# A change to a kernel

A Trainium2 kernel in raw Bass. Each change is traced through the code before it is run; then its result is given, and at the end why.

## The inputs

From the reference program:

~~~python
kernel_name = 'mk_prb_d1_jaxref_r8_c86ae5'
~~~

The reference program's inputs, by name, type and shape:

~~~text
L0_attn_x: float32 [1, 2048, 128]
L0_attn_ln1_g: float32 [128]
L0_attn_ln1_b: float32 [128]
L0_attn_qkv_w: float32 [128, 384]
L0_attn_qkv_b: float32 [384]
L0_attn_gate_w: float32 [128, 128]
L0_attn_gate_b: float32 [128]
L0_attn_out_w: float32 [128, 128]
L0_attn_out_b: float32 [128]
L0_attn_pos_bias: float32 [38, 16]
L0_attn_ln2_g: float32 [128]
L0_attn_ln2_b: float32 [128]
L0_attn_fc1_w: float32 [128, 512]
L0_attn_fc1_b: float32 [512]
L0_attn_fc2_w: float32 [512, 128]
L0_attn_fc2_b: float32 [128]
L0_ffn_router_weight: float32 [8, 128]
L0_ffn_router_bias: float32 [8]
L0_ffn_gate_up_proj: float32 [8, 128, 256]
L0_ffn_gate_up_bias: float32 [8, 256]
L0_ffn_down_proj: float32 [8, 128, 128]
L0_ffn_down_bias: float32 [8, 128]
~~~

## The kernel

This version passes the check below. Parts that the changes do not touch are left out, as marked.

~~~python
import concourse.bass as bass
from concourse import mybir
from contextlib import ExitStack
TOKENS, D = 2048, 128
TILES = TOKENS // 128
QUARTERS, QT = 4, 4
HEADS, HD = 16, 8
HG = HEADS // 4
WINDOW = 64
FF, EXPERTS, INNER = 512, 8, 128
FC = FF // 128
EPS = 1e-5
CLOSED = -1e30
FAR = (48, 64, 96, 128, 192)
NFAR = len(FAR)
LIMIT, ALPHA = 7.0, 1.702
STEPS = 32
C_G1, C_B1, C_G2, C_B2, C_BQ, C_BK, C_GU, C_F1 = 0, 1, 2, 3, 4, 5, 6, 22
N_COLS = C_F1 + FC
R_QKV, R_GATE, R_ROUTER, R_OUT, R_FC2 = 0, 384, 512, 520, 648
N_ROW = 776
def shifted_pieces(n, first_tile):
    a, back = n % 4, n // 4
    out = []
    if a < 4:
        out.append((a, 4, 0, back))
    if a:
        out.append((0, a, 4 - a, back + 1))
    return [(g0, g1, s0, b, max(0, b - first_tile)) for g0, g1, s0, b in out]
def build(nc, x, ident, anti, headmask, before, onehot, cols, row, far_bias, band, w_tok, w_qk_router,
          gate_up, down, down_bias, fc1, fc2, out_w, out):
    fp32, fp32r = mybir.dt.float32, mybir.dt.float32r
    ALU, ACT, AX = mybir.AluOpType, mybir.ActivationFunctionType, mybir.AxisListType
    qkv_dram = nc.dram_tensor("qkv_scratch", (128, 4, 3, TILES, 32), fp32, kind="Internal").ap()
    far_dram = nc.dram_tensor("far_scratch", (QUARTERS, 4, 4, 32, QT * 36), fp32, kind="Internal").ap()
    with ExitStack() as ctx:
        def sb(name, shape, dt=fp32):
            return ctx.enter_context(nc.sbuf_tensor(name, shape, dt))
        def sem(name):
            return ctx.enter_context(nc.semaphore(name))
# ... lines 41 to 58 left out
        cols_sb = sb("cols_sb", [128, N_COLS])
        up_bias1 = sb("up_bias1", [128, EXPERTS])
        row_sb = sb("row_sb", [128, N_ROW])
        far_bias_sb = sb("far_bias_sb", [128, NFAR, HG])
# ... lines 63 to 88 left out
        vbd = sb("vbd", [128, 2, 4 * QT, 32, 4])
        prob = sb("prob", [128, 2, 8, WINDOW])
        prob_t = sb("prob_t", [128, 2, 8, WINDOW])
        mnear = sb("mnear", [128, 2, 8])
# ... lines 93 to 104 left out
        mix_t = xf[:, 0, :]
        g_act = sb("g_act", [128, 2, 512])
        u_act = sb("u_act", [128, 2, 512])
        th_act = sb("th_act", [128, 2, 512])
        rank_a = th_act[:].rearrange("p b n -> p (b n)")
        rank_b = u_act[:].rearrange("p b n -> p (b n)")
        anti_raw = u_act[:, 0, 0:128]
        band_raw = u_act[:, 1, 0:HG * WINDOW].rearrange("p (h w) -> p h w", h=HG)
        hid = vbd[:, :, :, :, :].rearrange("p b s x j -> p b (s x j)").rearrange("p b (f n) -> p b f n", f=FC)
        bank = [ctx.enter_context(nc.psum_tensor(f"bank{i}", [128, 512], fp32)) for i in range(8)]
# ... lines 115 to 123 left out
        names = ("stats_done aggr_done sd_done dve_chain normed x_tr h_tr x_hi x_lo xf_done h_hi h_lo logits_ps "
                 "qk_ps qt_done kt_done tok_ps tok_done gate_pre gate_tanh gate_done split_done consts_done "
                 "zeroed pool_chain logit_sh logit_exp weights_done w_tr w_hi w_lo "
                 "w_hi2 db_done db_hi vbd_done qm_done sfar_done far_sh far_exp mfar_done score_ps near_max "
                 "shifted near_exp sum_done probt_done gate_ps up_ps wrep_ps g_raw u_raw g_half u_clip g_tanh "
                 "glu_done gu_done act_done acc_ps acc_done o_ps o_done lfar_done inv_done ofar_done o_tr mix1 "
                 "mix2 mix_done mix_tr mixt_done attn_ps x1_done bias_added base_done fc1_ps hid_done fc2_ps "
                 "y_done h2_tr h2_aff h2_hi h2_lo stats2 mall_done normed2 w3_zeroed down_ps o_pv").split()
        S = {n: sem(n) for n in names}
        SPLITS = ([(wtok_hi, wtok_lo, 0, 512), (wqk_hi, wqk_lo, 0, 264)]
                  + [(gu_hi, gu_lo, 512 * i, 512) for i in range(4)] + [(fc1_hi, fc1_lo, 0, 512)])
        SPLIT_SRC = [w_tok, w_qk_router] + [gate_up[:, 512 * i:512 * i + 512] for i in range(4)] + [fc1]
        N_GU = 3
        def flat2(t):
            ap = t[:]
            return ap.rearrange("p e n -> p (e n)") if len(t.shape) == 3 else ap
        FAR_SHIFT = (0, 2, 3, 4, 6)
        N_SMALL = 16 * 14
        N_MAT = 16 * 4
        with nc.Block() as block:
# ... lines 144 to 170 left out
                def keys48(q):
                    for j in range(4):
                        for half in range(2):
                            n, r0, rs0 = (1, 16, 0) if half else (2, 0, 16)
                            for g0, g1, s0, back, skip in shifted_pieces(n, QT * q):
                                for w in (1, 2):
                                    dst = kv48[32 * j + r0:32 * j + r0 + 16, q % 2, w - 1, :, :].rearrange(
                                        "p (g t) x -> p g t x", g=4)[:, g0:g1, skip:QT, :]
                                    src = by_g[s0:s0 + g1 - g0, rs0:rs0 + 16, j, w,
                                               QT * q - back + skip:QT * q - back + QT, :]
                                    sp.dma_start(dst, src.rearrange("g r t x -> r g t x")).then_inc(k48_in[q], 16)
# ... lines 182 to 222 left out
            def k48_total(q):
                return 16 * sum(4 * 2 * len(shifted_pieces(n, QT * q)) for n in (1, 2))
            @block.gpsimd
            def _(pool):
                P = nc.gpsimd
                chain = [0]
                def link(ins):
                    chain[0] += 1
                    ins.then_inc(S["pool_chain"], 1)
                    pool.wait_ge(S["pool_chain"], chain[0])
# ... lines 233 to 238 left out
                def split(s):
                    hi, lo, at, n = SPLITS[s]
                    raw = stage[:, s % 2, 0:n]
                    pool.wait_ge(stage_in[s % 2], 16 * (s // 2 + 1))
                    if s == 0:
                        qcols = raw[:, 0:384].rearrange("p (j w x) -> p j w x", j=4, w=3)[:, :, 0, :]
                        link(P.tensor_scalar(qcols, qcols, HD ** -0.5, None, ALU.mult))
                    if s == 1:
                        link(P.tensor_scalar(raw[:, 0:128], raw[:, 0:128], HD ** -0.5, None, ALU.mult))
                    link(P.tensor_copy(flat2(hi)[:, at:at + n], raw))
                    P.tensor_tensor(flat2(lo)[:, at:at + n], raw, flat2(hi)[:, at:at + n].bitcast(fp32),
                                    ALU.subtract).then_inc(S["split_done"], 1)
                split(0)
                split(1)
                pool.wait_ge(small_in, N_SMALL)
                P.tensor_scalar(cols_sb[:, C_BQ:C_BQ + 1], cols_sb[:, C_BQ:C_BQ + 1], HD ** -0.5, None, ALU.mult)
                qrow = row_sb[:, 0:384].rearrange("p (j w x) -> p j w x", j=4, w=3)[:, :, 0, :]
                P.tensor_scalar(qrow, qrow, HD ** -0.5, None, ALU.mult)
                P.tensor_scalar(up_bias1[:], cols_sb[:, C_GU:C_GU + 16].rearrange("p (e h) -> p e h", h=2)[:, :, 1],
                                1.0, None, ALU.add)
                P.tensor_copy(anti_sb[:], anti_raw)
# ... lines 260 to 268 left out
                def far_scores(q):
# ... lines 270 to 275 left out
                    for f, n in enumerate(FAR_SHIFT):
                        if f == 0:
                            last = P.tensor_tensor(pv, qv,
                                                   kv48[:, q % 2, 0, :, :].rearrange("p (g t) x -> p g t x", g=4),
                                                   ALU.mult)
                        else:
                            for g0, g1, s0, back, skip in shifted_pieces(n, QT * q):
# ... lines 283 to 285 left out
                                last = P.tensor_tensor(pv[:, g0:g1, skip:QT, :],
                                                       qv[:, g0:g1, skip:QT, :],
                                                       hg_kv[:, 0, s0:s0 + g1 - g0, t0 + skip:t0 + QT, :], ALU.mult)
                        link(last)
                        p8 = prod[:].rearrange("p (n d) -> p n d", d=HD)
# ... lines 291 to 312 left out
                def far_output(q):
# ... lines 314 to 322 left out
                    for f, n in enumerate(FAR_SHIFT):
                        pf = sfar[:, q % 2, f, :].rearrange("p (g n) -> p g n", g=4)
                        if f == 0:
# ... lines 326 to 328 left out
                            link(P.tensor_tensor(
                                o, sfar[:, q % 2, 0, :].rearrange("p (s h) -> p s h", h=HG).unsqueeze(3).to_broadcast(
                                    [128, 4 * QT, HG, HD]),
                                kv48[:, q % 2, 1, :, :].rearrange("p s (h d) -> p s h d", d=HD), ALU.mult))
                            continue
                        pieces = [p for p in shifted_pieces(n, QT * q) if p[4] < QT]
                        for g0, g1, s0, back, skip in pieces:
                            t0 = QT * q - back
                            last = P.tensor_tensor(
# ... lines 338 to 340 left out
                                hg_kv[:, 1, s0:s0 + g1 - g0, t0 + skip:t0 + QT, :].rearrange(
                                    "p g t (h d) -> p g (t h) d", d=HD), ALU.mult)
                        link(last)
                        for g0, g1, s0, back, skip in pieces:
# ... lines 345 to 354 left out
                P.tensor_tensor(x_sb[:], x_sb[:], row_sb[:, R_FC2:R_FC2 + D].unsqueeze(1).to_broadcast(
                    [128, TILES, D]), ALU.add).then_inc(S["bias_added"], 1)
                P.tensor_scalar(gate[:], gate[:], 0.5, 0.5, ALU.mult, ALU.add).then_inc(S["gate_done"], 1)
                far_scores(1)
                split(len(SPLITS) - 1)
# ... lines 360 to 371 left out
            def _(act):
                A = nc.scalar
                def col(c):
                    return cols_sb[:, c:c + 1]
                act.wait_ge(S["aggr_done"], 1)
                A.activation(sd[:, 0, :], mv[:, :, 1], ACT.Sqrt, bias=EPS).then_inc(S["sd_done"], 1)
                act.wait_ge(S["dve_chain"], 3)
                A.activation(sd[:, 1, :], rs[:, 1, :], ACT.Sqrt, bias=EPS).then_inc(S["sd_done"], 1)
                for q in range(QUARTERS):
                    ts = slice(512 * q, 512 * q + 512)
# ... lines 382 to 389 left out
                    act.wait_ge(S["qk_ps"], 2 * q + 1)
                    A.activation(qt[:, ts], bank[2][:], ACT.Identity, bias=col(C_BQ)).then_inc(S["qt_done"], 1)
                    act.wait_ge(S["qk_ps"], 2 * q + 2)
                    A.activation(kt[:, 32 + 512 * q:32 + 512 * q + 512], bank[3][:], ACT.Identity,
                                 bias=col(C_BK)).then_inc(S["kt_done"], 1)
                act.wait_ge(S["logit_sh"], 1)
                A.activation(logit[:], logit[:], ACT.Exp).then_inc(S["logit_exp"], 1)
                for q in range(QUARTERS):
                    act.wait_ge(S["gate_pre"], QT * q + QT)
                    t = slice(QT * q, QT * q + QT)
                    A.activation(gate[:, t, :], gate[:, t, :], ACT.Tanh, scale=0.5).then_inc(S["gate_tanh"], 1)
                act.wait_ge(small_in, N_SMALL)
                act.wait_ge(S["zeroed"], 1)
                A.copy(db3[0:8, :], db_raw[:])
                A.copy(db3[32:40, :], db_raw[:]).then_inc(S["db_hi"], 1)
                act.wait_ge(S["w3_zeroed"], 1)
                for q in range(QUARTERS):
                    ts = slice(512 * q, 512 * q + 512)
                    act.wait_ge(S["w_tr"], q + 1)
                    A.copy(w3[0:8, ts], bank[7][0:8, :])
                    A.copy(w3[64:72, ts], bank[7][0:8, :]).then_inc(S["w_hi"], 1)
                def v_blocks(q):
                    act.wait_ge(hg_in[q], 16 * 12)
                    if q >= 2:
                        act.wait_ge(S["o_pv"], 8 * (q - 1) + 4)
                    for j in range(4):
                        last = A.copy(vbd[32 * j:32 * j + 32, q % 2, :, :, j].rearrange("p (g t) x -> p g (t x)", g=4),
                                      hg_kv[32 * j:32 * j + 32, 1, :, QT * q:QT * q + QT, :].rearrange(
                                          "p g t x -> p g (t x)"))
                    last.then_inc(S["vbd_done"], 1)
                def near_out(c):
                    act.wait_ge(S["o_pv"], 4 * c + 4)
                    if c == 0:
                        act.wait_ge(qkv_out[QUARTERS - 1], 16)
                    if c >= 4 and c % 2 == 0:
                        act.wait_ge(S["o_tr"], c // 2 - 1)
                    A.copy(onear[:, (c // 2) % 2, 256 * (c % 2):256 * (c % 2) + 256], bank[2][:, 0:256]
                           ).then_inc(S["o_done"], 1)
                def far_weights(q):
                    act.wait_ge(S["far_sh"], q + 1)
                    A.activation(sfar[:, q % 2, :, :], sfar[:, q % 2, :, :], ACT.Exp).then_inc(S["far_exp"], 1)
                def mix_evac(q):
                    act.wait_ge(S["mix_tr"], q + 1)
                    A.copy(mix_t, bank[7][:]).then_inc(S["mixt_done"], 1)
                v_blocks(0)
                for i in range(STEPS):
                    e = i % EXPERTS
                    act.wait_ge(S["gate_ps"], i + 1)
                    if i >= 2:
                        act.wait_ge(S["glu_done"], i - 1)
                    A.activation(g_act[:, i % 2, :], bank[3][:], ACT.Identity,
                                 bias=col(C_GU + 2 * e)).then_inc(S["g_raw"], 1)
                    act.wait_ge(S["up_ps"], i + 1)
                    if i >= 2:
                        act.wait_ge(S["down_ps"], i - 1)
                    A.activation(u_act[:, i % 2, :], bank[4][:], ACT.Identity,
                                 bias=up_bias1[:, e:e + 1]).then_inc(S["u_raw"], 1)
                    act.wait_ge(S["shifted"], i + 1)
                    if i >= 2:
                        act.wait_ge(S["probt_done"], i - 1)
                    A.activation(prob[:, i % 2, :, :], prob[:, i % 2, :, :], ACT.Exp).then_inc(S["near_exp"], 1)
                    act.wait_ge(S["g_half"], i + 1)
                    A.activation(th_act[:, i % 2, :], g_act[:, i % 2, :], ACT.Tanh, scale=ALPHA).then_inc(S["g_tanh"], 1)
                    if i % 4 == 1 and i > 4:
                        near_out(i // 4 - 1)
                    if i % 8 == 1 and i > 8:
                        far_weights(i // 8 - 1)
                    if i % 8 == 5 and i // 8 < QUARTERS - 1:
                        v_blocks(i // 8 + 1)
                    if i % 8 == 6 and i > 8:
                        mix_evac(i // 8 - 1)
                near_out(7)
                far_weights(3)
                mix_evac(3)
                act.wait_ge(S["stats2"], 1)
                A.activation(sd[:, 0, :], mv[:, :, 1], ACT.Sqrt, bias=EPS).then_inc(S["sd_done"], 1)
                for q in range(QUARTERS):
                    act.wait_ge(S["h2_aff"], q + 1)
                    A.copy(xt_hi[:, 512 * q:512 * q + 512], xf[:, q % 2, :]).then_inc(S["h2_hi"], 1)
                    for f in range(FC):
                        act.wait_ge(S["fc1_ps"], FC * q + f + 1)
                        if q >= 2 and f == 0:
                            act.wait_ge(S["fc2_ps"], q - 1)
                        A.activation(hid[:, q % 2, f, :], bank[2 + f][:], ACT.Gelu,
                                     bias=col(C_F1 + f)).then_inc(S["hid_done"], 1)
            @block.vector
            def _(dve):
                V = nc.vector
                chain = [0]
                def link(ins):
                    chain[0] += 1
                    ins.then_inc(S["dve_chain"], 1)
                    dve.wait_ge(S["dve_chain"], chain[0])
                def col(c):
                    return cols_sb[:, c:c + 1]
                for t in range(TILES):
                    if t % QT == 0:
                        dve.wait_ge(x_in[t // QT], 16)
                    last = V.bn_stats(stats[:, t, :], x_sb[:, t, :])
                last.then_inc(S["stats_done"], 1)
                dve.wait_ge(S["stats_done"], 1)
                for t in range(TILES):
                    last = V.bn_aggr(mv[:, t, :], stats[:, t, :])
                last.then_inc(S["aggr_done"], 1)
                dve.wait_ge(S["sd_done"], 1)
                link(V.reciprocal(rs[:, 0, :], sd[:, 0, :]))
                link(V.tensor_tensor(rs[:, 1, :], mv[:, :, 1], rs[:, 0, :], ALU.mult))
                link(V.tensor_tensor(rs[:, 1, :], rs[:, 1, :], rs[:, 0, :], ALU.mult))
                for t in range(TILES):
                    last = V.tensor_scalar(xn0[:, t, :], x_sb[:, t, :], mv[:, t, 0:1], rs[:, 0, t:t + 1],
                                           ALU.subtract, ALU.mult)
                dve.wait_ge(S["sd_done"], 2)
                link(V.reciprocal(rs[:, 2, :], sd[:, 1, :]))
                link(V.tensor_tensor(rs[:, 3, :], rs[:, 2, :], rs[:, 0, :], ALU.mult))
                for t in range(TILES):
                    last = V.tensor_scalar(gate[:, t, :], x_sb[:, t, :], mv[:, t, 0:1], rs[:, 3, t:t + 1],
                                           ALU.subtract, ALU.mult)
                    if t % QT == QT - 1:
                        last.then_inc(S["normed"], 1)
                dve.wait_ge(small_in, N_SMALL)
                def operands(q):
                    ts = slice(512 * q, 512 * q + 512)
                    dve.wait_ge(S["h_tr"], q + 1)
                    if q >= 2:
                        dve.wait_ge(S["h_lo"], q - 1)
                    V.tensor_scalar(xf[:, q % 2, :], bank[1][:], col(C_G1), col(C_B1), ALU.mult, ALU.add
                                    ).then_inc(S["xf_done"], 1)
                    dve.wait_ge(S["x_hi"], q + 1)
# ... lines 518 to 544 left out
                link(V.tensor_tensor(logit[:], bank[6][:, 0:TILES * EXPERTS].rearrange("p (t e) -> p t e", e=EXPERTS),
                                     row_sb[:, R_ROUTER:R_ROUTER + EXPERTS].unsqueeze(1).to_broadcast(
                                         [128, TILES, EXPERTS]), ALU.add))
                link(V.tensor_reduce(logit_m[:, 0, :], logit[:], AX.X, ALU.max))
                V.tensor_tensor(logit[:], logit[:], logit_m[:, 0, :].unsqueeze(2).to_broadcast(
                    [128, TILES, EXPERTS]), ALU.subtract).then_inc(S["logit_sh"], 1)
# ... lines 551 to 557 left out
                link(V.tensor_tensor(equal, equal, before_sb[:].rearrange("p (a b) -> p a b", a=EXPERTS).unsqueeze(1)
                                     .to_broadcast([128, TILES, EXPERTS, EXPERTS]), ALU.mult))
                link(V.tensor_tensor(greater, e4t, e4, ALU.is_gt))
                link(V.tensor_tensor(equal, equal, greater, ALU.add))
# ... lines 562 to 566 left out
                link(V.tensor_scalar(rank, rank, 2.0, None, ALU.is_lt))
                link(V.tensor_tensor(rank, rank, logit[:].rearrange("p t e -> p (t e)"), ALU.mult))
                V.tensor_tensor(rank_a[:, 0:TILES * EXPERTS].rearrange("p (t e) -> p t e", e=EXPERTS),
                                rank.rearrange("p (t e) -> p t e", e=EXPERTS),
                                logit_m[:, 2, :].unsqueeze(2).to_broadcast([128, TILES, EXPERTS]), ALU.mult
                                ).then_inc(S["normed2"], 1)
                dve.wait_ge(S["db_hi"], 1)
# ... lines 574 to 580 left out
                def masked_q(c):
                    dve.wait_ge(S["qt_done"], c // 2 + 1)
                    if c >= 2:
                        dve.wait_ge(S["score_ps"], 4 * (c - 1))
                    for j in range(4):
                        last = V.tensor_scalar(qm[:, c % 2, j, :], qt[:, 256 * c:256 * c + 256],
                                               headmask_sb[:, j:j + 1], None, ALU.mult)
                    last.then_inc(S["qm_done"], 1)
                def far_max(q):
                    dve.wait_ge(S["sfar_done"], q + 1)
                    V.tensor_reduce(mfar[:, q % 2].rearrange("p g t h -> p (g t h)"),
                                    sfar[:, q % 2, :, :].rearrange("p f n -> p n f"), AX.X, ALU.max
                                    ).then_inc(S["mfar_done"], 1)
                def sums_and_transpose(i):
                    c, h = i // 4, i % 4
                    q, tl = c // 2, 2 * (c % 2)
                    dve.wait_ge(S["near_exp"], i + 1)
                    if i >= 2:
                        dve.wait_ge(S["o_pv"], i - 1)
                    V.tensor_reduce(lsum[:, q % 2, :, tl:tl + 2, h].rearrange("p g t -> p t g"),
                                    prob[:, i % 2].rearrange("p (t g) w -> p t g w", t=2), AX.X, ALU.add
                                    ).then_inc(S["sum_done"], 1)
                    V.transpose(prob_t[:, i % 2].rearrange("p s w -> p (s w)"),
                                prob[:, i % 2].rearrange("p s w -> p (s w)")).then_inc(S["probt_done"], 1)
                def expert_out(i):
                    dve.wait_ge(S["g_tanh"], i + 1)
                    V.scalar_tensor_tensor(out=th_act[:, i % 2, :], in0=th_act[:, i % 2, :], scalar=1.0,
                                           in1=g_act[:, i % 2, :], op0=ALU.add, op1=ALU.mult).then_inc(S["glu_done"], 1)
                    dve.wait_ge(S["glu_done"], i + 1)
                    V.tensor_tensor(u_act[:, i % 2, :], th_act[:, i % 2, :], u_act[:, i % 2, :], ALU.mult
                                    ).then_inc(S["gu_done"], 1)
                    dve.wait_ge(S["gu_done"], i + 1)
                    dve.wait_ge(S["wrep_ps"], i + 1)
                    V.tensor_tensor(u_act[:, i % 2, :], u_act[:, i % 2, :], bank[5][:], ALU.mult
                                    ).then_inc(S["act_done"], 1)
                def acc_out(q):
                    dve.wait_ge(S["down_ps"], EXPERTS * (q + 1))
                    t = slice(QT * q, QT * q + QT)
                    if q == 0:
                        dve.wait_ge(S["bias_added"], 1)
                    V.tensor_tensor(x_sb[:, t, :], x_sb[:, t, :], bank[6][:].rearrange("p (t c) -> p t c", c=D),
                                    ALU.add).then_inc(S["acc_done"], 1)
                def far_sum(q):
                    dve.wait_ge(S["far_exp"], q + 1)
                    if q >= 2:
                        dve.wait_ge(far_out[q - 2], 64)
                    dve.wait_ge(S["sum_done"], 8 * q + 8)
                    link(V.tensor_reduce(lfar[:, q % 2, :], sfar[:, q % 2, :, :].rearrange("p f n -> p n f"),
                                         AX.X, ALU.add))
                    link(V.tensor_tensor(lfar[:, q % 2, :], lfar[:, q % 2, :],
                                         lsum[:, q % 2].rearrange("p g t h -> p (g t h)"), ALU.add))
                    if q == 0:
                        dve.wait_ge(S["zeroed"], 1)
                    V.reciprocal(ofar[:, q % 2, :, 32:36], lfar[:, q % 2, :].rearrange("p (s h) -> p s h", h=HG)
                                 ).then_inc(S["inv_done"], 1)
                def mix_heads(q):
                    t = slice(QT * q, QT * q + QT)
                    dve.wait_ge(far_in[q], 16)
                    dve.wait_ge(S["o_tr"], q + 1)
                    if q >= 1:
                        dve.wait_ge(S["mix_tr"], q)
                    if q == 0:
                        dve.wait_ge(S["gate_done"], 1)
                    V.tensor_tensor(mix, bank[7][:].rearrange("p (t x j) -> p t x j", t=QT, j=4),
                                    ofar_tok[:, :, :, 0:32].rearrange("p j t x -> p t x j"), ALU.add
                                    ).then_inc(S["mix1"], 1)
                    dve.wait_ge(S["mix1"], q + 1)
                    for tt in range(QT):
                        last = V.tensor_tensor(
                            mix[:, tt].rearrange("p (h d) j -> p h d j", d=HD),
                            mix[:, tt].rearrange("p (h d) j -> p h d j", d=HD),
                            ofar_tok[:, :, tt, 32:36].rearrange("p j h -> p h j").unsqueeze(2).to_broadcast(
                                [128, HG, HD, 4]), ALU.mult)
                    last.then_inc(S["mix2"], 1)
                    dve.wait_ge(S["mix2"], q + 1)
                    V.tensor_tensor(mix.rearrange("p t x j -> p t (x j)"), mix.rearrange("p t x j -> p t (x j)"),
                                    gate[:, t, :], ALU.mult).then_inc(S["mix_done"], 1)
                def residual(q):
                    t = slice(QT * q, QT * q + QT)
                    dve.wait_ge(S["attn_ps"], q + 1)
                    V.tensor_tensor(xn0[:, t, :], xn0[:, t, :], bank[7][:].rearrange("p (t c) -> p t c", c=D),
                                    ALU.add).then_inc(S["x1_done"], 1)
                    dve.wait_ge(S["x1_done"], q + 1)
                    for tt in range(QT * q, QT * q + QT):
                        last = V.bn_stats(stats[:, tt, :], xn0[:, tt, :])
                    last.then_inc(S["stats_done"], 1)
                masked_q(0)
                far_max(0)
                for i in range(STEPS):
                    c, h = i // 4, i % 4
                    q, tl = c // 2, 2 * (c % 2)
                    dve.wait_ge(S["score_ps"], i + 1)
                    V.tensor_reduce(mnear[:, i % 2, :], bank[i % 2][:].rearrange("p (s w) -> p s w", w=WINDOW),
                                    AX.X, ALU.max).then_inc(S["near_max"], 1)
                    dve.wait_ge(S["near_max"], i + 1)
                    if i % 8 == 0:
                        dve.wait_ge(S["mfar_done"], q + 1)
                        if q >= 2:
                            dve.wait_ge(S["far_sh"], q - 1)
                    mv_ = mall[:, q % 2, :, tl:tl + 2, h].rearrange("p g t -> p t g")
                    V.tensor_tensor(mv_, mnear[:, i % 2, :].rearrange("p (t g) -> p t g", t=2),
                                    mfar[:, q % 2, :, tl:tl + 2, h].rearrange("p g t -> p t g"), ALU.max
                                    ).then_inc(S["mall_done"], 1)
                    dve.wait_ge(S["mall_done"], i + 1)
                    if i >= 2:
                        dve.wait_ge(S["near_exp"], i - 1)
                    V.tensor_tensor(prob[:, i % 2].rearrange("p (t g) w -> p t g w", t=2),
                                    bank[i % 2][:].rearrange("p (t g w) -> p t g w", t=2, w=WINDOW),
                                    mv_.unsqueeze(3).to_broadcast([128, 2, 4, WINDOW]), ALU.subtract
                                    ).then_inc(S["shifted"], 1)
                    dve.wait_ge(S["g_raw"], i + 1)
                    V.tensor_scalar(g_act[:, i % 2, :], g_act[:, i % 2, :], LIMIT, 0.5, ALU.min, ALU.mult
                                    ).then_inc(S["g_half"], 1)
                    dve.wait_ge(S["u_raw"], i + 1)
                    V.tensor_scalar(u_act[:, i % 2, :], u_act[:, i % 2, :], 1.0 - LIMIT, 1.0 + LIMIT, ALU.max, ALU.min
                                    ).then_inc(S["u_clip"], 1)
                    if i >= 1:
                        sums_and_transpose(i - 1)
                        expert_out(i - 1)
                    if h == 1 and c + 1 < 8:
                        masked_q(c + 1)
                    if i % 8 == 1 and i > 8:
                        acc_out(q - 1)
                    if i % 8 == 2 and i > 8:
                        far_sum(q - 1)
                    if i % 8 == 5 and q + 1 < QUARTERS:
                        far_max(q + 1)
                    if i % 8 == 5 and q >= 1:
                        mix_heads(q - 1)
                    if i % 8 == 7 and q >= 1:
                        residual(q - 1)
                sums_and_transpose(STEPS - 1)
                expert_out(STEPS - 1)
                acc_out(3)
                far_sum(3)
                mix_heads(3)
                residual(3)
                dve.wait_ge(S["stats_done"], 1 + QUARTERS)
                for t in range(TILES):
                    last = V.bn_aggr(mv[:, t, :], stats[:, t, :])
                last.then_inc(S["stats2"], 1)
                dve.wait_ge(S["sd_done"], 3)
                link(V.reciprocal(rs[:, 0, :], sd[:, 0, :]))
                for q in range(QUARTERS):
                    for t in range(QT * q, QT * q + QT):
                        last = V.tensor_scalar(gate[:, t, :], xn0[:, t, :], mv[:, t, 0:1], rs[:, 0, t:t + 1],
                                               ALU.subtract, ALU.mult)
                    last.then_inc(S["normed"], 1)
                def ffn_operands(q):
                    ts = slice(512 * q, 512 * q + 512)
                    dve.wait_ge(S["h2_tr"], q + 1)
                    if q >= 2:
                        dve.wait_ge(S["h2_lo"], q - 1)
                    V.tensor_scalar(xf[:, q % 2, :], bank[q % 2][:], col(C_G2), col(C_B2), ALU.mult, ALU.add
                                    ).then_inc(S["h2_aff"], 1)
                    dve.wait_ge(S["h2_hi"], q + 1)
                    V.tensor_tensor(xt_lo[:, ts], xf[:, q % 2, :], xt_hi[:, ts].bitcast(fp32), ALU.subtract
                                    ).then_inc(S["h2_lo"], 1)
                def ffn_out(q):
                    t = slice(QT * q, QT * q + QT)
                    dve.wait_ge(S["fc2_ps"], q + 1)
                    dve.wait_ge(S["base_done"], q + 1)
                    V.tensor_tensor(x_sb[:, t, :], x_sb[:, t, :], bank[6 + q % 2][:].rearrange("p (t c) -> p t c", c=D),
                                    ALU.add).then_inc(S["y_done"], 1)
                ffn_operands(0)
                for q in range(1, QUARTERS):
                    ffn_operands(q)
                    ffn_out(q - 1)
                ffn_out(3)
            @block.tensor
            def _(pe):
                E = nc.tensor
                def three(out_ap, w_hi, w_lo, m_hi, m_lo, start=True):
                    E.matmul(out_ap, w_hi, m_hi, start=start, stop=False)
                    E.matmul(out_ap, w_lo, m_hi, start=False, stop=False)
                    return E.matmul(out_ap, w_hi, m_lo, start=False, stop=True)
                def transposes(q):
                    pe.wait_ge(S["normed"], q + 1)
                    if q >= 1:
                        pe.wait_ge(S["x_lo"], q)
                        pe.wait_ge(S["xf_done"], q)
                    for tt in range(QT):
                        last = E.transpose(bank[0][:, 128 * tt:128 * tt + 128], xn0[:, QT * q + tt, :], ident_sb[:])
                    last.then_inc(S["x_tr"], 1)
                    for tt in range(QT):
                        last = E.transpose(bank[1][:, 128 * tt:128 * tt + 128], gate[:, QT * q + tt, :], ident_sb[:])
                    last.then_inc(S["h_tr"], 1)
# ... lines 768 to 799 left out
                for q in range(QUARTERS):
# ... lines 801 to 806 left out
                    last.then_inc(S["w_tr"], 1)
                def scores(i):
                    c, h = i // 4, i % 4
                    b = bank[i % 2]
                    if h == 0:
                        pe.wait_ge(S["qm_done"], c + 1)
                        pe.wait_ge(S["kt_done"], c // 2 + 1)
                    if i == 0:
                        pe.wait_ge(S["consts_done"], 1)
                        pe.wait_ge(S["x_lo"], QUARTERS)
                        pe.wait_ge(S["xf_done"], QUARTERS)
                        pe.wait_ge(S["zeroed"], 1)
                    if i >= 2:
                        pe.wait_ge(S["shifted"], i - 1)
                    n0 = 0
                    if c == 0:
                        E.matmul(b[:, 0:WINDOW], anti_sb[:], band0_hi[:, h, :], start=True, stop=False,
                                 skip_group_check=True)
                        E.matmul(b[:, 32:WINDOW], anti_sb[:], band_lo[:, h, 32:], start=False, stop=False,
                                 skip_group_check=True)
                        n0 = 1
                    n = 8 - n0
                    for k, part in enumerate((band_hi, band_lo)):
                        E.matmul(b[:, WINDOW * n0:512].rearrange("p (s w) -> p s w", w=WINDOW), anti_sb[:],
                                 part[:, h, :].unsqueeze(1).to_broadcast([128, n, WINDOW]),
                                 start=(k == 0 and n0 == 0), stop=False, skip_group_check=True)
                    for s in range(8):
                        for j in range(4):
                            last = E.matmul(b[32 * j:32 * j + 32, WINDOW * s:WINDOW * s + WINDOW],
                                            qm[32 * h:32 * h + 32, c % 2, j, 32 * s:32 * s + 32],
                                            kt[32 * h:32 * h + 32, 256 * c + 32 * s:256 * c + 32 * s + WINDOW],
                                            start=False, stop=True, skip_group_check=True,
                                            tile_position=(32 * h, 32 * j))
                    last.then_inc(S["score_ps"], 1)
                def weighted_v(i):
                    c, h = i // 4, i % 4
                    if h == 0:
                        pe.wait_ge(S["vbd_done"], c // 2 + 1)
                        if c >= 1:
                            pe.wait_ge(S["o_done"], c)
                    pe.wait_ge(S["probt_done"], i + 1)
                    if i == 0:
                        pe.wait_ge(S["qt_done"], QUARTERS)
                    for s in range(8):
                        st = 8 * c + s
                        for half in range(2):
                            kst = st - 1 + half
                            if kst < 0:
                                continue
                            slot, tile, g = (kst // 16) % 2, (kst // 4) % QT, kst % 4
                            last = E.matmul(bank[2][32 * h:32 * h + 32, 32 * s:32 * s + 32],
                                            vbd[:, slot, QT * g + tile, 8 * h:8 * h + 8, :].rearrange("p x j -> p (x j)"),
                                            prob_t[:, i % 2, s, 32 * half:32 * half + 32],
                                            start=(half == 0 or st == 0), stop=(half == 1), skip_group_check=True,
                                            tile_position=(0, 32 * h))
                    last.then_inc(S["o_pv"], 1)
                def experts_in(i):
                    q, e = i // EXPERTS, i % EXPERTS
                    ts = slice(512 * q, 512 * q + 512)
                    if i == 0:
                        pe.wait_ge(S["kt_done"], QUARTERS)
                        pe.wait_ge(S["gate_pre"], TILES)
                    if q == 0 and e % 2 == 0:
                        pe.wait_ge(S["split_done"], N_GU + e // 2)
                    for half, done, b, free in ((0, "gate_ps", 3, "g_raw"), (1, "up_ps", 4, "u_raw")):
                        if i >= 1:
                            pe.wait_ge(S[free], i)
                        ws = slice(INNER * half, INNER * half + INNER)
                        three(bank[b][:], gu_hi[:, e, ws], gu_lo[:, e, ws], xt_hi[:, ts], xt_lo[:, ts]
                              ).then_inc(S[done], 1)
                def weight_rows(i):
                    q, e = i // EXPERTS, i % EXPERTS
                    if e == 0:
                        pe.wait_ge(S["w_lo"], q + 1)
                    if i >= 1:
                        pe.wait_ge(S["act_done"], i)
                    E.matmul(bank[5][:], onehot_sb[:, e, :], w3[0:40, 512 * q:512 * q + 512], start=True, stop=True
                             ).then_inc(S["wrep_ps"], 1)
                def experts_out(i):
                    q, e = i // EXPERTS, i % EXPERTS
                    if e == 0:
                        if q == 0:
                            pe.wait_ge(S["db_done"], 1)
                            pe.wait_ge(S["logit_sh"], 1)
                        else:
                            pe.wait_ge(S["acc_done"], q)
                        for tt in range(QT):
                            t = QT * q + tt
                            E.matmul(bank[6][:, 128 * tt:128 * tt + 128], w3[:, 128 * t:128 * t + 128], db3[:],
                                     start=(tt == 0), stop=False, skip_group_check=True)
                    pe.wait_ge(S["act_done"], i + 1)
                    for tt in range(QT):
                        last = E.matmul(bank[6][:, 128 * tt:128 * tt + 128], u_act[:, i % 2, 128 * tt:128 * tt + 128],
                                        down_sb[:, e, :], start=False, stop=(e == EXPERTS - 1), skip_group_check=True)
                    last.then_inc(S["down_ps"], 1)
                def heads_to_tokens(q):
                    pe.wait_ge(S["o_done"], 2 * q + 2)
                    if q == 0:
                        pe.wait_ge(S["w_lo"], QUARTERS)
                    else:
                        pe.wait_ge(S["x1_done"], q)
                    for tt in range(QT):
                        last = E.transpose(bank[7][:, 128 * tt:128 * tt + 128],
                                           onear[:, q % 2, 128 * tt:128 * tt + 128], ident_sb[:])
                    last.then_inc(S["o_tr"], 1)
                def mix_to_channels(q):
                    pe.wait_ge(S["mix_done"], q + 1)
                    for tt in range(QT):
                        last = E.transpose(bank[7][:, 128 * tt:128 * tt + 128],
                                           mix[:, tt].rearrange("p x j -> p (x j)"), ident_sb[:])
                    last.then_inc(S["mix_tr"], 1)
                def attention_out(q):
                    if q == 0:
                        pe.wait_ge(mat_in, 32)
                    pe.wait_ge(S["mixt_done"], q + 1)
                    for tt in range(QT):
                        last = E.matmul(bank[7][:, 128 * tt:128 * tt + 128], mix_t[:, 128 * tt:128 * tt + 128],
                                        outw_sb[:], start=True, stop=True)
                    last.then_inc(S["attn_ps"], 1)
                for i in range(STEPS):
                    scores(i)
                    experts_in(i)
                    if i >= 1:
                        weighted_v(i - 1)
                        experts_out(i - 1)
                    weight_rows(i)
                    if i % 8 == 4 and i > 8:
                        heads_to_tokens(i // 8 - 1)
                    if i % 8 == 6 and i > 8:
                        mix_to_channels(i // 8 - 1)
                    if i % 8 == 7 and i > 8:
                        attention_out(i // 8 - 1)
                weighted_v(STEPS - 1)
                experts_out(STEPS - 1)
                heads_to_tokens(3)
                mix_to_channels(3)
                attention_out(3)
                def ffn_transposes(q):
                    pe.wait_ge(S["normed"], QUARTERS + q + 1)
                    if q >= 2:
                        pe.wait_ge(S["h2_aff"], q - 1)
                    for tt in range(QT):
                        last = E.transpose(bank[q % 2][:, 128 * tt:128 * tt + 128], gate[:, QT * q + tt, :], ident_sb[:])
                    last.then_inc(S["h2_tr"], 1)
                def ffn_up(q):
                    ts = slice(512 * q, 512 * q + 512)
                    pe.wait_ge(S["h2_lo"], q + 1)
                    for f in range(FC):
                        if q >= 1:
                            pe.wait_ge(S["hid_done"], FC * (q - 1) + f + 1)
                        ws = slice(128 * f, 128 * f + 128)
                        three(bank[2 + f][:], fc1_hi[:, ws], fc1_lo[:, ws], xt_hi[:, ts], xt_lo[:, ts]
                              ).then_inc(S["fc1_ps"], 1)
                def ffn_down(q):
                    pe.wait_ge(S["hid_done"], FC * q + FC)
                    if q == 0:
                        pe.wait_ge(S["acc_done"], QUARTERS)
                    if q >= 2:
                        pe.wait_ge(S["y_done"], q - 1)
                    for tt in range(QT):
                        for f in range(FC):
                            last = E.matmul(bank[6 + q % 2][:, 128 * tt:128 * tt + 128],
                                            hid[:, q % 2, f, 128 * tt:128 * tt + 128], fc2_sb[:, f, :],
                                            start=(f == 0), stop=(f == FC - 1))
                    last.then_inc(S["fc2_ps"], 1)
                pe.wait_ge(S["split_done"], len(SPLITS))
                ffn_transposes(0)
# ... lines 974 to 979 left out
def kernel(**inputs):
# ... lines 981 to 987 left out
    def by_group(w):
        return w.reshape(w.shape[:-1] + (4, 4, 8)).swapaxes(-1, -2).reshape(w.shape)
# ... lines 990 to 1004 left out
    before = (np.arange(8)[None, :] < np.arange(8)[:, None]).astype(f32).reshape(1, 64)
# ... lines 1006 to 1016 left out
    aps = [nc.dram_tensor(k, v.shape, mybir.dt.from_np(v.dtype), kind="ExternalInput").ap() for k, v in arrays.items()]
    y = nc.dram_tensor("y", (TOKENS, D), mybir.dt.float32, kind="ExternalOutput").ap()
# ... lines 1019 to 1022 left out
~~~

## The check

Each version is built for the chip and then run in the instruction-level simulator with its race detector on. The run must end, and the outputs must be finite and agree with the reference within bounds. A version can fail by a data race, a semaphore race, a deadlock, NaN or inf, wrong values, a read of memory that it has not written, or a refusal by the build. The simulator fills memory that was never written with NaN and refuses most reads of bytes that still belong to an earlier tile.

## Change 1, to the kernel above

~~~diff
--- before.py
+++ after.py
@@ -432,31 +432,33 @@
                     act.wait_ge(S["mix_tr"], q + 1)
                     A.copy(mix_t, bank[7][:]).then_inc(S["mixt_done"], 1)
                 v_blocks(0)
-                for i in range(STEPS):
-                    e = i % EXPERTS
-                    act.wait_ge(S["gate_ps"], i + 1)
-                    if i >= 2:
-                        act.wait_ge(S["glu_done"], i - 1)
-                    A.activation(g_act[:, i % 2, :], bank[3][:], ACT.Identity,
-                                 bias=col(C_GU + 2 * e)).then_inc(S["g_raw"], 1)
-                    act.wait_ge(S["up_ps"], i + 1)
-                    if i >= 2:
-                        act.wait_ge(S["down_ps"], i - 1)
-                    A.activation(u_act[:, i % 2, :], bank[4][:], ACT.Identity,
-                                 bias=up_bias1[:, e:e + 1]).then_inc(S["u_raw"], 1)
-                    act.wait_ge(S["shifted"], i + 1)
-                    if i >= 2:
-                        act.wait_ge(S["probt_done"], i - 1)
-                    A.activation(prob[:, i % 2, :, :], prob[:, i % 2, :, :], ACT.Exp).then_inc(S["near_exp"], 1)
-                    act.wait_ge(S["g_half"], i + 1)
-                    A.activation(th_act[:, i % 2, :], g_act[:, i % 2, :], ACT.Tanh, scale=ALPHA).then_inc(S["g_tanh"], 1)
+                for i in range(STEPS + 1):
+                    if i < STEPS:
+                        act.wait_ge(S["shifted"], i + 1)
+                        A.activation(prob[:, i % 2, :, :], prob[:, i % 2, :, :], ACT.Exp).then_inc(S["near_exp"], 1)
+                    if i >= 1:
+                        act.wait_ge(S["g_half"], i)
+                        A.activation(th_act[:, (i - 1) % 2, :], g_act[:, (i - 1) % 2, :], ACT.Tanh, scale=ALPHA
+                                     ).then_inc(S["g_tanh"], 1)
+                    if i < STEPS:
+                        e = i % EXPERTS
+                        act.wait_ge(S["gate_ps"], i + 1)
+                        if i >= 2:
+                            act.wait_ge(S["glu_done"], i - 1)
+                        A.activation(g_act[:, i % 2, :], bank[3][:], ACT.Identity,
+                                     bias=col(C_GU + 2 * e)).then_inc(S["g_raw"], 1)
+                        act.wait_ge(S["up_ps"], i + 1)
+                        if i >= 2:
+                            act.wait_ge(S["down_ps"], i - 1)
+                        A.activation(u_act[:, i % 2, :], bank[4][:], ACT.Identity,
+                                     bias=up_bias1[:, e:e + 1]).then_inc(S["u_raw"], 1)
                     if i % 4 == 1 and i > 4:
                         near_out(i // 4 - 1)
                     if i % 8 == 1 and i > 8:
                         far_weights(i // 8 - 1)
                     if i % 8 == 5 and i // 8 < QUARTERS - 1:
                         v_blocks(i // 8 + 1)
-                    if i % 8 == 6 and i > 8:
+                    if i % 8 == 7 and i > 8:
                         mix_evac(i // 8 - 1)
                 near_out(7)
                 far_weights(3)
@@ -664,6 +666,13 @@
                     for tt in range(QT * q, QT * q + QT):
                         last = V.bn_stats(stats[:, tt, :], xn0[:, tt, :])
                     last.then_inc(S["stats_done"], 1)
+                def clips(i):
+                    dve.wait_ge(S["g_raw"], i + 1)
+                    V.tensor_scalar(g_act[:, i % 2, :], g_act[:, i % 2, :], LIMIT, 0.5, ALU.min, ALU.mult
+                                    ).then_inc(S["g_half"], 1)
+                    dve.wait_ge(S["u_raw"], i + 1)
+                    V.tensor_scalar(u_act[:, i % 2, :], u_act[:, i % 2, :], 1.0 - LIMIT, 1.0 + LIMIT, ALU.max, ALU.min
+                                    ).then_inc(S["u_clip"], 1)
                 masked_q(0)
                 far_max(0)
                 for i in range(STEPS):
@@ -683,18 +692,13 @@
                                     ).then_inc(S["mall_done"], 1)
                     dve.wait_ge(S["mall_done"], i + 1)
                     if i >= 2:
-                        dve.wait_ge(S["near_exp"], i - 1)
+                        dve.wait_ge(S["probt_done"], i - 1)
                     V.tensor_tensor(prob[:, i % 2].rearrange("p (t g) w -> p t g w", t=2),
                                     bank[i % 2][:].rearrange("p (t g w) -> p t g w", t=2, w=WINDOW),
                                     mv_.unsqueeze(3).to_broadcast([128, 2, 4, WINDOW]), ALU.subtract
                                     ).then_inc(S["shifted"], 1)
-                    dve.wait_ge(S["g_raw"], i + 1)
-                    V.tensor_scalar(g_act[:, i % 2, :], g_act[:, i % 2, :], LIMIT, 0.5, ALU.min, ALU.mult
-                                    ).then_inc(S["g_half"], 1)
-                    dve.wait_ge(S["u_raw"], i + 1)
-                    V.tensor_scalar(u_act[:, i % 2, :], u_act[:, i % 2, :], 1.0 - LIMIT, 1.0 + LIMIT, ALU.max, ALU.min
-                                    ).then_inc(S["u_clip"], 1)
                     if i >= 1:
+                        clips(i - 1)
                         sums_and_transpose(i - 1)
                         expert_out(i - 1)
                     if h == 1 and c + 1 < 8:
@@ -705,13 +709,15 @@
                         far_sum(q - 1)
                     if i % 8 == 5 and q + 1 < QUARTERS:
                         far_max(q + 1)
-                    if i % 8 == 5 and q >= 1:
+                    if i % 8 == 6 and q >= 1:
                         mix_heads(q - 1)
-                    if i % 8 == 7 and q >= 1:
-                        residual(q - 1)
+                    if i % 8 == 1 and q >= 2:
+                        residual(q - 2)
+                clips(STEPS - 1)
                 sums_and_transpose(STEPS - 1)
                 expert_out(STEPS - 1)
                 acc_out(3)
+                residual(2)
                 far_sum(3)
                 mix_heads(3)
                 residual(3)
@@ -923,21 +929,22 @@
                         last = E.matmul(bank[7][:, 128 * tt:128 * tt + 128], mix_t[:, 128 * tt:128 * tt + 128],
                                         outw_sb[:], start=True, stop=True)
                     last.then_inc(S["attn_ps"], 1)
-                for i in range(STEPS):
-                    scores(i)
-                    experts_in(i)
-                    if i >= 1:
-                        weighted_v(i - 1)
-                        experts_out(i - 1)
-                    weight_rows(i)
-                    if i % 8 == 4 and i > 8:
+                for i in range(STEPS + 2):
+                    if i < STEPS:
+                        scores(i)
+                    if i >= 2:
+                        weighted_v(i - 2)
+                        experts_out(i - 2)
+                    if 1 <= i <= STEPS:
+                        weight_rows(i - 1)
+                    if i < STEPS:
+                        experts_in(i)
+                    if i % 8 == 5 and i > 8:
                         heads_to_tokens(i // 8 - 1)
-                    if i % 8 == 6 and i > 8:
+                    if i % 8 == 7 and i > 8:
                         mix_to_channels(i // 8 - 1)
-                    if i % 8 == 7 and i > 8:
-                        attention_out(i // 8 - 1)
-                weighted_v(STEPS - 1)
-                experts_out(STEPS - 1)
+                    if i % 8 == 0 and i > 8:
+                        attention_out(i // 8 - 2)
                 heads_to_tokens(3)
                 mix_to_channels(3)
                 attention_out(3)
~~~

### Trace

1. The diff in order.
   - ACT loop: 33 trips. Exp(i) comes first without its `probt_done` wait, then Tanh(i-1) into `th_act[(i-1)%2]`, then the g and u evacuations of banks 3 and 4. `mix_evac` moves from i%8==6 to 7.
   - DVE: `clips(i)` is new (`g_half`, `u_clip`) and runs as `clips(i-1)`. The shift waits for `probt_done` instead of `near_exp`. `mix_heads` moves to i%8==6, `residual(q-2)` to i%8==1, and the tail gains `clips(31)` and `residual(2)`.
   - PE: 34 trips in the order scores(i), weighted_v(i-2), experts_out(i-2), weight_rows(i-1), experts_in(i). The bank 7 stages move to 5, 7 and 0 modulo 8.

2. Exp without its wait. Could Exp(i) write `prob[i%2]` while transpose(i-2) reads it? Exp(i) needs `shifted` i+1. The DVE increments that after `dve.wait_ge(S["probt_done"], i - 1)`, which is transpose(i-2). At i=2 the wait is 1, from `sums_and_transpose(0)` on DVE trip 1; at i=31 it is 30, from trip 30. The sum of step i-2 precedes that transpose on the same queue, and the Trainium skill states strict FIFO for VectorE.

3. The dropped `near_exp` wait. Must shift(i) follow Exp(i-2)? `sums_and_transpose(i-2)` waits for `near_exp` i-1 before its transpose, whose completion is `probt_done` i-1. The new wait therefore implies the old one.

4. `th_act`. Tanh(i-1) overwrites what `gu` of step i-3 read. Tanh(i-1) needs `g_half` i, issued in DVE trip i. Trip i-2 ran `expert_out(i-3)`, including the wait `gu_done` i-2. For Tanh(0), `rank_a` holds router data; ACT has waited for `w_tr` 4 before this loop, so the rank write it carried is consumed. Tanh(31) on ACT trip 32 has slot 1 and `g_half` 32 from the tail's `clips(31)`.

5. `g_act` and `u_act`. The g write of trip i reuses the slot of i-2. `glu_done` i-1 is the last reader, and Tanh(i-2) was on ACT trip i-1 and feeds that reader. The u write needs `down_ps` i-1, thus experts_out(i-2) on PE trip i, before experts_in(i). DVE's last multiply of i-2 precedes that through `act_done` i-1. For i=0, the u write follows `up_ps` 1, which follows scores(0) with `consts_done`; that order is kept, so `anti_raw` and `band_raw` in `u_act` remain covered.

6. Can the first trips circulate?
   - PE 0: scores(0), experts_in(0). DVE 0: shift(0). ACT 0: Exp(0), g(0), u(0).
   - PE 1: scores(1), weight_rows(0), experts_in(1), needing `g_raw` and `u_raw` 1.
   - DVE 1: shift(1), clips(0), sums(0), then expert_out(0), needing `g_tanh` 1 and `wrep_ps` 1.
   - ACT 1: Exp(1) needs `shifted` 2, already issued before clips(0); Tanh(0) needs `g_half` 1.
   - PE 2: scores(2) needs `shifted` 1, weighted_v(0) needs `probt_done` 1, experts_out(0) needs `act_done` 1.
   Every demand points to an earlier item.

7. A middle trip, 17.
   - PE: weighted_v(15), experts_out(15) with `act_done` 16 from DVE 16, weight_rows(16) with the same count, experts_in(17).
   - ACT: g, u, then near_out(3), wanting `o_pv` 16 (met by weighted_v(15)), then far_weights(1).
   - DVE: expert_out(16), then acc_out(1) with `down_ps` 16, then residual(0) with `attn_ps` 1.
   - PE 18: weighted_v(16) wants `o_done` 4, from near_out(3), and `vbd_done` 3, from ACT trip 13; experts_out(16) wants `acc_done` 2, from DVE 17.
   Does v_blocks(2) on ACT 13 wait too far ahead? It needs `o_pv` 12, which is weighted_v(11) on PE 13, before experts_in(13). v_blocks(3) needs 20, on PE 21. No cycle.

8. `prob_t`, bank 2, banks 0/1 and bank 5. Transpose(i-1) waits for `o_pv` i-2, the reader weighted_v(i-3), on PE trip i-1. Bank 2 is rewritten at step 4c only after `o_done` c. Scores(i) waits for `shifted` i-1, which frees bank i%2. weight_rows(i-1) waits for `act_done` i-1, the last read of bank 5. experts_in waits for `g_raw` i and `u_raw` i on banks 3 and 4.

9. Bank 7 has a longer cycle now. For q=0: heads_to_tokens on PE 13 (`o_done` 2 from ACT 9), mix_heads on DVE 14, mix_to_channels on PE 15, mix_evac on ACT 15, attention_out on PE 16, residual on DVE 17. heads_to_tokens(1) on PE 21 waits for `x1_done` 1, from DVE 17. For q=1: 21, 22, 23, 23, 24, 25; heads_to_tokens(2) on PE 29 waits for `x1_done` 2, met on DVE 25. Every overwrite has its wait: `mix_done` before the mix transposes, `mixt_done` before the projection. `onear` slot 0 is rewritten by near_out(4) on ACT 21 after `o_tr` 1, and slot 1 by near_out(6), on ACT 29, after `o_tr` 2 (slot (6//2)%2 = 1).

10. The far side. DVE trip 18 far_sum(1) wants `far_exp` 2 from ACT 17 and `sum_done` 16 from sums(15) on trip 16. The far_output, far_scores and the pool tail lines are left out. Would a pool wait on `x1_done` stall `far_sh`? residual(0) lies on DVE 17 and depends on PE 16; ACT 17 issues Tanh(16) before far_weights(1), so DVE reaches residual(0) even then. The same holds at 25.

11. The ends. PE 31 does mix_to_channels(2); ACT 31 mix_evac(2). PE 32: weighted_v(30), experts_out(30) with `act_done` 31 from DVE 31, weight_rows(31), attention_out(2) with `mixt_done` 3. Trip 33: weighted_v(31), experts_out(31). DVE tail: clips(31), sums(31), expert_out(31) wanting `g_tanh` 32 from ACT 32 and `wrep_ps` 32 from PE 32, acc_out(3) with `down_ps` 32 from PE 33, residual(2) with `attn_ps` 3, far_sum(3). heads_to_tokens(3) waits for `x1_done` 3, given by residual(2), and `o_done` 8, from near_out(7), which waits for `o_pv` 32. far_weights(3) follows on ACT before mix_evac(3), so far_sum(3) is served. Each residual runs once, in order 0, 1, 2, 3, so the `x1_done` and `stats_done` values match; all counts total 32 or 4.

12. The FFN reuse of `xf`, `vbd` as `hid` and banks 2 to 7 starts behind `stats2` and `normed`, after residual(3), and ACT has passed `o_pv` 32. Operands and dtypes of the moved instructions are unchanged, so no legality question arises.

13. Weighing: no cycle and no unordered pair appears. The riskiest access is Exp(i) in place on `prob[i%2]` without its own wait, closed by `dve.wait_ge(S["probt_done"], i - 1)` before the shift. Residual doubt lies in the omitted pool and sync lines. The forecast is a pass.

Verdict before the run: it passes the check (chance of passing: 88 in 100).

### Result

The version passed the check.

## Why change 1 passed

A near version deadlocked:

~~~text
DeadlockException: Deadlock detected!
simulate(): machine quiescent with 20 timeline(s) still parked — deadlock:
  core 0 I-1560: parked on SemWait { wait: SyncWait { sync_type: semaphore, id: 177, ant_name: Some("wrep_ps"), wait_mode: sem_ge_imm, wait_value: Some(6), wait_reg: None }, receive_overhead_ns: 7 }
  core 0 I-212: parked on SemWait { wait: SyncWait { sync_type: semaphore, id: 192, ant_name: Some("ofar_done"), wait_mode: sem_ge_imm, wait_value: Some(1), wait_reg: None }, receive_overhead_ns: 0 }
[cut]
~~~

From that version to this one:

~~~diff
--- before.py
+++ after.py
@@ -453,5 +453,5 @@
                         A.activation(u_act[:, i % 2, :], bank[4][:], ACT.Identity,
                                      bias=up_bias1[:, e:e + 1]).then_inc(S["u_raw"], 1)
-                    if i % 4 == 2 and i > 4:
+                    if i % 4 == 1 and i > 4:
                         near_out(i // 4 - 1)
                     if i % 8 == 1 and i > 8:
@@ -459,5 +459,5 @@
                     if i % 8 == 5 and i // 8 < QUARTERS - 1:
                         v_blocks(i // 8 + 1)
-                    if i % 8 == 6 and i > 8:
+                    if i % 8 == 7 and i > 8:
                         mix_evac(i // 8 - 1)
                 near_out(7)
@@ -704,5 +704,5 @@
                     if h == 1 and c + 1 < 8:
                         masked_q(c + 1)
-                    if i % 8 == 2 and i > 8:
+                    if i % 8 == 1 and i > 8:
                         acc_out(q - 1)
                     if i % 8 == 2 and i > 8:
@@ -712,5 +712,5 @@
                     if i % 8 == 6 and q >= 1:
                         mix_heads(q - 1)
-                    if i % 8 == 0 and q >= 2:
+                    if i % 8 == 1 and q >= 2:
                         residual(q - 2)
                 clips(STEPS - 1)
@@ -942,8 +942,8 @@
                     if i % 8 == 5 and i > 8:
                         heads_to_tokens(i // 8 - 1)
-                    if i % 8 == 6 and i > 8:
+                    if i % 8 == 7 and i > 8:
                         mix_to_channels(i // 8 - 1)
-                    if i % 8 == 7 and i > 8:
-                        attention_out(i // 8 - 1)
+                    if i % 8 == 0 and i > 8:
+                        attention_out(i // 8 - 2)
                 heads_to_tokens(3)
                 mix_to_channels(3)
~~~

The weak point is a circular wait through PE's order. PE trip i runs `weighted_v(i - 2)` and `experts_out(i - 2)` before `weight_rows(i - 1)` and `experts_in(i)`, so a result they need must not sit on ACT or DVE behind a wait that `weight_rows(i - 1)` or `experts_in(i)` serves. The rule comes from the code: each engine passes its waits in program order.

At PE trip 6, `weighted_v(4)` waits for `o_done` 1. In the passing version `if i % 4 == 1 and i > 4:` puts `near_out(0)` on ACT trip 5. The near version had `i % 4 == 2`, ACT trip 6, behind the wait for `gate_ps` 7. That comes from `experts_in(6)`, which PE reaches only after `weighted_v(4)`. `weight_rows(5)` is stuck too, so `expert_out(5)` waits for `wrep_ps` 6, the value in the message. The other wait in the message, for `ofar_done` 1, stands in lines left out and is likely downstream.

The `acc_out` line holds the same trap. With `i % 8 == 2`, `acc_out(0)` follows `expert_out(9)`, which needs `wrep_ps` 10 from `weight_rows(9)`, while `experts_out(8)` before it on PE waits for `acc_done` 1. That second cycle was masked by the first, so it is not run. `if i % 8 == 1 and i > 8:` avoids it on DVE trip 9.

On a chip. No chip run of this version is shown, and a pass in the simulator leaves that open.

The trace in hindsight. The forecast was right. Step 7 decided it: it pairs `weighted_v(16)` on PE 18 with `near_out(3)` on ACT 17, and `experts_out(16)` with `acc_out(1)` on DVE 17, the two one-trip margins the near version lost. It did not try the first instance, PE 6, where that version stopped.

Step 11 is false in "all counts total 32 or 4": `o_done` totals 8, as the same step uses, and `stats_done` totals 5. The conclusion stands.

Step 13 names Exp(i) on `prob` as the riskiest access; it is ordered, as step 2 shows. Step 10 rested partly on left-out pool lines; the pass settles that doubt for the simulator.

To carry over. When a software pipeline is reskewed so that consumers run before the same trip's producers on one engine, place each periodic helper's trip against the first consumer that waits for it, and check that the helper is not queued behind something that consumer's engine issues later.
